# Idle-time TensorE transposes to hold the matmul clock up across the scan tail, both expert prologues and the attention tail

A Trainium2 kernel in raw Bass, reviewed for correctness before it was run.

## The reference

~~~python
import numpy as np
import jax
import jax.numpy as jnp
def _softmax(x, axis=-1):
    return jax.nn.softmax(x, axis=axis)
def _gelu(x):
    return jax.nn.gelu(x, approximate=True)
def _silu(x):
    return jax.nn.silu(x)
def _sigmoid(x):
    return jax.nn.sigmoid(x)
def _layernorm(x, axis=-1, eps=1e-05):
    m = jnp.mean(x, axis=axis, keepdims=True)
    v = jnp.var(x, axis=axis, keepdims=True)
    return (x - m) / jnp.sqrt(v + eps)
def _scatter_add(tgt, idx, src, axis=0):
    return tgt.at[idx].add(src)
def _segment_sum(src, seg, n):
    return jax.ops.segment_sum(src, seg, n)
kernel_name = 'mk_hybrid_d1_jaxref_r8_bfaee2'
def setup_inputs(seed: int=0):
    np.random.seed(seed)
    _w = jnp.asarray
    def _L0_attn_a_setup():
        import jax, jax.numpy as jnp
        import numpy as np
        B, S, HID, NH = (8, 512, 128, 16)
        D = HID // NH
        LN_EPS = 1e-05
        def _l2norm(a):
            n = jnp.sqrt(jnp.sum(a * a, axis=-1, keepdims=True))
            return a / jnp.maximum(n, 1e-12)
        key = jax.random.key(seed)
        ks = jax.random.split(key, 8)
        s = 0.02
        x = jax.random.normal(ks[0], (B, S, HID), jnp.float32)
        Wq = jax.random.normal(ks[1], (HID, NH * D), jnp.float32) * s
        Wk = jax.random.normal(ks[2], (HID, NH * D), jnp.float32) * s
        Wv = jax.random.normal(ks[3], (HID, NH * D), jnp.float32) * s
        Wbeta = jax.random.normal(ks[4], (HID, NH), jnp.float32) * s
        Wg = jax.random.normal(ks[5], (HID, NH * D), jnp.float32) * s
        Wout = jax.random.normal(ks[6], (NH * D, HID), jnp.float32) * s
        ln_g = jnp.ones((NH * D,), jnp.float32)
        ln_b = jnp.zeros((NH * D,), jnp.float32)
        return {'x': x, 'Wq': Wq, 'Wk': Wk, 'Wv': Wv, 'Wbeta': Wbeta, 'Wg': Wg, 'Wout': Wout, 'ln_g': ln_g, 'ln_b': ln_b}
    _L0_attn_a_in = _L0_attn_a_setup()
    def _L0_attn_b_setup():
        import jax, jax.numpy as jnp
        import numpy as np
        B, N, D = (4, 512, 128)
        H, F = (16, 128)
        HD = D // H
        key = jax.random.key(seed)
        k1, k2, k3, k4, k5 = jax.random.split(key, 5)
        x = jax.random.normal(k1, (B, N, D), dtype=jnp.float32)
        W_qkv = jax.random.normal(k2, (3 * D, D), dtype=jnp.float32) * np.sqrt(2.0 / D)
        proj = jax.random.normal(k3, (H, HD, F), dtype=jnp.float32) / np.sqrt(HD)
        W_out = jax.random.normal(k4, (D, D), dtype=jnp.float32) * np.sqrt(2.0 / D)
        b_out = jnp.zeros((D,), dtype=jnp.float32)
        return {'x': x, 'W_qkv': W_qkv, 'proj': proj, 'W_out': W_out, 'b_out': b_out}
    _L0_attn_b_in = _L0_attn_b_setup()
    def _L0_ffn_setup():
        import jax, jax.numpy as jnp
        import numpy as np
        import math
        N_EXP = 8
        TOP_K = 2
        CAPACITY_FACTOR = 1.25
        def _capacity(num_tokens):
            cap = math.floor(TOP_K * CAPACITY_FACTOR * num_tokens / N_EXP)
            cap += cap % 2
            return int(cap)
        key = jax.random.key(seed)
        k1, k2, k3, k4 = jax.random.split(key, 4)
        B, C, d = (4, 128, 128)
        x = jax.random.normal(k1, (B, C, d), dtype=jnp.float32)
        w_g = jax.random.normal(k2, (d, N_EXP), dtype=jnp.float32) * 0.02
        c_fc = jax.random.normal(k3, (N_EXP, d, 4 * d), dtype=jnp.float32) * 0.02
        c_proj = jax.random.normal(k4, (N_EXP, 4 * d, d), dtype=jnp.float32) * 0.02
        return {'x': x, 'w_g': w_g, 'c_fc': c_fc, 'c_proj': c_proj}
    _L0_ffn_in = _L0_ffn_setup()
    _d = {'L0_attn_a_x': _L0_attn_a_in['x'], 'L0_attn_a_Wq': _L0_attn_a_in['Wq'], 'L0_attn_a_Wk': _L0_attn_a_in['Wk'], 'L0_attn_a_Wv': _L0_attn_a_in['Wv'], 'L0_attn_a_Wbeta': _L0_attn_a_in['Wbeta'], 'L0_attn_a_Wg': _L0_attn_a_in['Wg'], 'L0_attn_a_Wout': _L0_attn_a_in['Wout'], 'L0_attn_a_ln_g': _L0_attn_a_in['ln_g'], 'L0_attn_a_ln_b': _L0_attn_a_in['ln_b'], 'L0_attn_b_W_qkv': _L0_attn_b_in['W_qkv'], 'L0_attn_b_proj': _L0_attn_b_in['proj'], 'L0_attn_b_W_out': _L0_attn_b_in['W_out'], 'L0_attn_b_b_out': _L0_attn_b_in['b_out'], 'L0_ffn_w_g': _L0_ffn_in['w_g'], 'L0_ffn_c_fc': _L0_ffn_in['c_fc'], 'L0_ffn_c_proj': _L0_ffn_in['c_proj']}
    _x0 = _d['L0_attn_a_x']
    _d['L0_attn_a_x'] = jax.random.normal(jax.random.fold_in(jax.random.key(seed), 1), (1, 2048, 128), dtype=_x0.dtype)
    del _x0
    return _d
def reference(L0_attn_a_x, L0_attn_a_Wq, L0_attn_a_Wk, L0_attn_a_Wv, L0_attn_a_Wbeta, L0_attn_a_Wg, L0_attn_a_Wout, L0_attn_a_ln_g, L0_attn_a_ln_b, L0_attn_b_W_qkv, L0_attn_b_proj, L0_attn_b_W_out, L0_attn_b_b_out, L0_ffn_w_g, L0_ffn_c_fc, L0_ffn_c_proj):
    def _L0_attn_a_ref(x, Wq, Wk, Wv, Wbeta, Wg, Wout, ln_g, ln_b):
        import jax, jax.numpy as jnp
        import numpy as np
        B, S, HID, NH = (8, 512, 128, 16)
        D = HID // NH
        LN_EPS = 1e-05
        def _l2norm(a):
            n = jnp.sqrt(jnp.sum(a * a, axis=-1, keepdims=True))
            return a / jnp.maximum(n, 1e-12)
        b, s, _ = x.shape
        nh = Wbeta.shape[1]
        d = Wq.shape[1] // nh
        q = _l2norm((x @ Wq).reshape(b, s, nh, d))
        k = _l2norm((x @ Wk).reshape(b, s, nh, d))
        v = (x @ Wv).reshape(b, s, nh, d)
        beta = jax.nn.sigmoid(x @ Wbeta)
        qT = jnp.moveaxis(q, 1, 0)
        kT = jnp.moveaxis(k, 1, 0)
        vT = jnp.moveaxis(v, 1, 0)
        bT = jnp.moveaxis(beta, 1, 0)
        state0 = jnp.zeros((b, nh, d, d), x.dtype)
        def step(state, inp):
            qt, kt, vt, bt = inp
            kk = kt[..., :, None] * kt[..., None, :]
            bb = bt[..., None, None]
            state = state * (1.0 - bb * kk) + bb * (vt[..., :, None] * kt[..., None, :])
            out_t = jnp.einsum('bhij,bhj->bhi', state, qt)
            return (state, out_t)
        _, outs = jax.lax.scan(step, state0, (qT, kT, vT, bT))
        out = jnp.moveaxis(outs, 0, 1).reshape(b, s, nh * d)
        mu = jnp.mean(out, axis=-1, keepdims=True)
        var = jnp.mean((out - mu) ** 2, axis=-1, keepdims=True)
        out = (out - mu) / jnp.sqrt(var + LN_EPS) * ln_g + ln_b
        out = out * jax.nn.silu(x @ Wg)
        return out @ Wout
    def _L0_attn_b_ref(x, W_qkv, proj, W_out, b_out):
        import jax, jax.numpy as jnp
        import numpy as np
        B, N, D = (4, 512, 128)
        H, F = (16, 128)
        HD = D // H
        b, n, d = x.shape
        qkv = x @ W_qkv.T
        q, k, v = jnp.split(qkv, 3, axis=-1)
        reshp = lambda t: t.reshape(b, n, H, HD).transpose(0, 2, 1, 3)
        q, k, v = (reshp(q), reshp(k), reshp(v))
        q_p = jax.nn.elu(jnp.einsum('bhnd,hdf->bhnf', q, proj)) + 1.0
        k_p = jax.nn.elu(jnp.einsum('bhnd,hdf->bhnf', k, proj)) + 1.0
        kv = jnp.einsum('bhnf,bhnd->bhfd', k_p, v)
        attn = jnp.einsum('bhnf,bhfd->bhnd', q_p, kv)
        k_sum = k_p.sum(axis=2)
        z = 1.0 / (jnp.einsum('bhnf,bhf->bhn', q_p, k_sum) + 1e-08)
        attn = attn * z[..., None]
        attn = attn.transpose(0, 2, 1, 3).reshape(b, n, d)
        return attn @ W_out.T + b_out
    def _L0_ffn_ref(x, w_g, c_fc, c_proj):
        import jax, jax.numpy as jnp
        import numpy as np
        import math
        N_EXP = 8
        TOP_K = 2
        CAPACITY_FACTOR = 1.25
        def _capacity(num_tokens):
            cap = math.floor(TOP_K * CAPACITY_FACTOR * num_tokens / N_EXP)
            cap += cap % 2
            return int(cap)
        B, C, d = x.shape
        T = B * C
        cap = _capacity(T)
        xt = x.reshape(T, d)
        logits = xt @ w_g
        top_v, top_i = jax.lax.top_k(logits, TOP_K)
        full = jnp.full_like(logits, -jnp.inf)
        full = full.at[jnp.arange(T)[:, None], top_i].set(top_v)
        probs = jax.nn.softmax(full, axis=-1)
        exp_mask = jax.nn.one_hot(top_i, N_EXP, dtype=jnp.int32)
        exp_mask = jnp.transpose(exp_mask, (1, 0, 2))
        exp_rank = jnp.cumsum(exp_mask.reshape(TOP_K * T, N_EXP), axis=0) - 1
        exp_rank = exp_rank.reshape(TOP_K, T, N_EXP)
        exp_mask = exp_mask * (exp_rank < cap).astype(jnp.int32)
        exp_rank = jnp.sum(exp_mask * exp_rank, axis=-1)
        exp_weights = exp_mask.astype(x.dtype) * probs[None]
        rank_oh = jax.nn.one_hot(exp_rank, cap, dtype=x.dtype)
        cb_weight = jnp.einsum('kte,ktc->tec', exp_weights, rank_oh)
        sec_mask = (cb_weight != 0).astype(x.dtype)
        exp_batches = jnp.einsum('tec,td->ecd', sec_mask, xt)
        h = jax.nn.gelu(jnp.einsum('ecd,edf->ecf', exp_batches, c_fc), approximate=False)
        exp_out = jnp.einsum('ecf,efd->ecd', h, c_proj)
        out = cb_weight.reshape(T, N_EXP * cap) @ exp_out.reshape(N_EXP * cap, d)
        return out.reshape(B, C, d)
    x = L0_attn_a_x
    x = x + _L0_attn_a_ref(_layernorm(x, axis=-1), L0_attn_a_Wq, L0_attn_a_Wk, L0_attn_a_Wv, L0_attn_a_Wbeta, L0_attn_a_Wg, L0_attn_a_Wout, L0_attn_a_ln_g, L0_attn_a_ln_b)
    x = x + _L0_ffn_ref(_layernorm(x, axis=-1), L0_ffn_w_g, L0_ffn_c_fc, L0_ffn_c_proj)
    x = x + _L0_attn_b_ref(_layernorm(x, axis=-1), L0_attn_b_W_qkv, L0_attn_b_proj, L0_attn_b_W_out, L0_attn_b_b_out)
    x = x + _L0_ffn_ref(_layernorm(x, axis=-1), L0_ffn_w_g, L0_ffn_c_fc, L0_ffn_c_proj)
    return x
_drawn_inputs = setup_inputs
def setup_inputs(seed=0):
    import zlib
    import numpy as np
    out = dict(_drawn_inputs(seed))
    spreads = {'L0_attn_a_ln_g': (1.0, 0.6), 'L0_attn_a_ln_b': (0.0, 2.0), 'L0_attn_b_b_out': (0.0, 0.1)}
    factors = {'L0_attn_a_Wv': 2.799, 'L0_attn_a_Wbeta': 23.841, 'L0_attn_b_proj': 3.14}
    for name, (base, spread) in spreads.items():
        noise = np.random.default_rng([zlib.crc32(name.encode()), seed]).standard_normal(out[name].shape)
        drawn = base * np.exp(spread * noise) if base else spread * noise
        out[name] = jnp.asarray(drawn.astype(out[name].dtype))
    for name, factor in factors.items():
        out[name] = (out[name] * factor).astype(out[name].dtype)
    return out
~~~

## The kernel before

This version passed the check below.

Parts that the change does not touch are left out, as marked.

~~~python
from contextlib import ExitStack
import concourse.bass as bass
from concourse import mybir
F32 = mybir.dt.float32
F32R = mybir.dt.float32r
BF16 = mybir.dt.bfloat16
I32 = mybir.dt.int32
ALU = mybir.AluOpType
ACT = mybir.ActivationFunctionType
AX_X = mybir.AxisListType.X
P = 128
TOK = 2048
D = 128
NT = TOK // P
H = 16
HD = D // H
EPS = 1e-5
BK = 512
NB = TOK // BK
TB = BK // P
QKVB = 3 * D + H
NSTEP = NB * HD
N_FIRST = 2
NE = 8
FF = 4 * D
NF = FF // P
CAP = 640
NS = CAP // P
HALF = CAP // 2
KT = 2 * NT
LT = KT + 2 * NT
ROW = D + 2
FAR = 65536.0
NG = 4
GH = H // NG
GR = GH * HD
STK = 3 * GR + 1
F = 128
PAIR = 2 * HD + 2
NK = 2 * NT
NQ = 8 * NB
N_SLOT = NQ + 3 * NB - 5
PUTS = ((0, 0), (1, 1), (2, 2), (3, 3), (4, 4), (4, 5), (5, 6), (5, 7))
def unit_slot(c, u):
    return 8 * c + u + max(0, c - 1) + 2 * max(0, c - 2) + (u > 4) * (c >= 1) + ((u > 3) + (u > 6)) * (c >= 2)
UNIT_AT = {unit_slot(c, u): (c, u) for c in range(NB) for u in range(8)}
OUT_AT = {unit_slot(c + 1, 4) + 1: c for c in range(NB - 1)}
ROUTE_AT = {unit_slot(c + 2, 3) + 1: c for c in range(NB - 2)}
RANK_AT = {unit_slot(c + 2, 6) + 1: c for c in range(NB - 2)}
def program(nc, x, Wq, Wk, Wv, Wbeta, Wg, Wout, ln_g, ln_b, W_qkv, proj, W_out, b_out, w_g, c_fc, c_proj, out):
    ctx = ExitStack()
    def sb(name, shape, dt=F32, stack=None):
        return (stack or ctx).enter_context(nc.sbuf_tensor(name, shape, dt))
    def sem(name):
        return ctx.enter_context(nc.semaphore(name))
    with ctx:
        ps = ctx.enter_context(nc.psum_tensor("ps", [P, 8, BK], F32))
# ... lines 58 to 87 left out
        slots_x = [nc.dram_tensor(f"slots_x{k}", [NE * CAP, ROW], F32).ap() for k in range(2)]
        chosen_y = [nc.dram_tensor(f"chosen_y{k}", [LT * P, D], F32).ap() for k in range(2)]
# ... lines 90 to 100 left out
        k_rows = nc.dram_tensor("k_rows", [NB, P, BK], F32).ap()
# ... lines 102 to 220 left out
        N_CONST = 4
# ... lines 222 to 252 left out
        def _(sp):
# ... lines 254 to 271 left out
            for c in range(NB):
# ... lines 273 to 275 left out
                for i in range(N_FIRST if c == 0 else 0, HD):
# ... lines 277 to 281 left out
                    if c == 3:
                        clear_y(0, 4 * i)
                        clear_y(0, KT + 4 * i)
            sp.dma_start(cproj_sb[:], c_proj.rearrange("e (c p) d -> p e c d", p=P)).then_inc(cproj_in, 16)
            def experts(k):
                if k == 0:
                    sp.wait_ge(xres_a, NB)
                else:
                    for c in range(NB):
                        sp.wait_ge(stk_in[c], 2 * 16 * 3 * NG)
                sp.dma_start(cfc_sb[:], c_fc.rearrange("e d f -> d e f")).then_inc(cfc_in, 16)
                if k == 0:
                    for j in range(0, LT, 4):
                        clear_y(1, j)
                sp.wait_ge(first_put, 16 * NT * (k + 1))
                for i in range(2):
                    sp.wait_ge(second_put[i], 16 * (NT // 2) * (k + 1))
                for e in range(NE):
                    b = e % 2
# ... lines 301 to 348 left out
        def _(pool):
# ... lines 350 to 405 left out
            def read_product(n):
                c, i = divmod(n, HD)
                if i == 0:
                    pool.wait_ge(q_ready, c + 1)
                pool.wait_ge(scan_done, n + 1)
                if c:
                    pool.wait_ge(out_ready, (c - 1) * 2 + i // 4 + 1)
                pool.tensor_tensor(read[:, i, :], state[:, i, :], qT[:, c % 2, :], ALU.mult).then_inc(read_ready, 1)
            def scatter(k, c, n):
# ... lines 415 to 418 left out
                if n == TB and c:
                    pool.wait_ge(second_put[(c - 1) % 2], 16 * TB * (k * NB // 2 + (c + 1) // 2))
                pool.indirect_dma_start(
                    out=slots_x[k], out_offset=bass.IndirectOffsetOnAxis(ap=put_at[:, c, kk, t:t + 1], axis=0),
                    in_=rows_x[:, kk * NT + c * TB + t, :], in_offset=None, bounds_check=NE * CAP - 1,
                    oob_is_err=False).then_inc(second_put[c % 2] if kk else first_put, 16)
            for n in range(N_FIRST, 5):
                decay_product(n)
            for n in range(NSTEP):
# ... lines 428 to 436 left out
                for late, j in PUTS:
                    b = due(n, 24 + late)
                    if b is not None:
                        scatter(0, b, j)
            read_product(NSTEP - 1)
            def experts(k):
                for c in range(NB):
                    for j in range(2 * TB):
                        if k == 0 and HD * c + 24 + PUTS[j][0] < NSTEP:
                            continue
                        if k == 1 and c == 1 and j == 0:
# ... lines 448 to 481 left out
            def inverse_root(c):
# ... lines 483 to 489 left out
                for it in range(3):
                    new = rstd[:, tt] if it == 2 else guess[:]
                    link_root(pool.tensor_tensor(y_sq[:], y, y, ALU.mult))
                    link_root(pool.tensor_tensor(y_sq[:], y_sq[:], half[:], ALU.mult))
# ... lines 494 to 508 left out
        def _(act):
# ... lines 510 to 512 left out
            act.dma_start(wall[:, 3 * D:QKVB], Wbeta).then_inc(wall_in, 16)
            def turned_x(c, bank):
                act.wait_ge(xn_turned[0], c + 1)
                copy(xnT[:, block_of(c)], ps[:, bank, :]).then_inc(xnT_ready[0], 1)
            def square(c):
                act.wait_ge(qk_mm, 2 * c + 2)
                mine = slice(0, 2) if c else slice(0, 1)
                act.activation(flat(squares[:, mine, :]), flat(ps[:, mine, :]), ACT.Square).then_inc(sq_ready, 1)
                if c:
                    act.wait_ge(k_ready, c)
                    act.wait_ge(q_ready, c)
                copy(flat(raw[:, mine, :]), flat(ps[:, mine, :])).then_inc(raw_ready, 1)
            def square_k0():
# ... lines 526 to 535 left out
            def norms(c):
                act.wait_ge(sumsq_mm, c + 2)
                if c:
                    act.activation(flat(norm[:]), ps[:, 7, 0:TB * 2 * H], ACT.Sqrt).then_inc(norm_ready, 1)
                else:
                    act.activation(norm[:, :, 0:H], halves_of(ps[:, 7, 0:TB * 2 * H])[:, :, 0, :],
                                   ACT.Sqrt).then_inc(norm_ready, 1)
            def widen(c, kinds=(1, 0)):
                for n in kinds:
                    if c == 0 and n:
                        act.wait_ge(rn_ready, 1)
                    else:
                        act.wait_ge(rn_ready, c + 2)
                    if c:
                        act.wait_ge(rep_mm, 2 * c - n)
                    copy(rwide[:, n, :, :].rearrange("p t (h d) -> p t h d", d=HD),
                         rnorm[:, :, n * H:(n + 1) * H].unsqueeze(3).broadcast_to((P, TB, H, HD))).then_inc(wide_ready, 1)
            def open_beta(c, bank):
                act.wait_ge(beta_mm, c + 1)
                act.activation(beta[:, block_of(c)], ps[:, bank, :], ACT.Sigmoid).then_inc(beta_ready, 1)
            def open_gate(c, bank):
                act.wait_ge(gate_mm, c + 1)
                act.activation(gate[:, block_of(c)], ps[:, bank, :], ACT.Silu).then_inc(gate_ready, 1)
            def one_minus(n):
                if n < N_FIRST:
                    act.wait_ge(first_made, n + 2)
                else:
                    act.wait_ge(product_ready, n - N_FIRST + 1)
                act.activation(decay[:, n % HD, :], decay[:, n % HD, :], ACT.Identity, scale=-1.0,
# ... lines 565 to 582 left out
            def ln_root(n, c, moments=None):
                act.wait_ge(ln_mv[n], tiles_past(n) + TB * (c + 1))
                var = mv[:, TB * c:TB * c + TB, 1] if moments is None else moments[:, :, 1]
                act.activation(std[:, TB * c:TB * c + TB], var, ACT.Sqrt, bias=eps_col[:]).then_inc(ln_std[n], 1)
            def ln_rows(n, c):
                if n == 4 and c < NB - 1:
                    act.wait_ge(root_ready, c + 1)
                else:
                    act.wait_ge(ln_shift[n], shifts_past(n) + (c + 1 if n == 2 else 1))
                if n == 4 and c == 0:
                    act.wait_ge(first_put, 16 * NT)
                    for i in range(2):
                        act.wait_ge(second_put[i], 16 * (NT // 2))
                for t in range(TB * c, TB * c + TB):
                    act.activation(rows_x[:, t, 0:D], xres[:, t, :], ACT.Identity, scale=rstd[:, t:t + 1],
                                   bias=shift[:, t:t + 1]).then_inc(ln_out[n], 1)
            def second_rows(n, c):
                act.wait_ge(ln_out[n], tiles_past(n) + TB * (c + 1))
                copy(rows_x[:, NT + TB * c:NT + TB * c + TB, 0:D],
                     rows_x[:, TB * c:TB * c + TB, 0:D]).then_inc(rows_made, 1)
            def turned_rows(n, c, bank):
                act.wait_ge(xn_turned[n], blocks_past(n) + c + 1)
                copy(xnT[:, block_of(c)], ps[:, bank, :]).then_inc(xnT_ready[n], 1)
            def stack_proj():
                act.wait_ge(proj_in, 16 * 3 * GH)
# ... lines 608 to 661 left out
            open_beta(1, 5)
            for n in range(NSTEP + 10 + HD):
                if n + 2 < NSTEP:
                    one_minus(n + 2)
                if n == 0:
# ... lines 667 to 749 left out
            def copy_at(c, gp):
# ... lines 751 to 753 left out
                copy(at_sb[:, c % 2, gp, :], ps[:, 6 + gp, :]).then_inc(at_ready, 1)
            def copy_attT(c, bank):
                act.wait_ge(att_turned, c + 1)
                if c:
                    act.wait_ge(o2_mm, c)
                copy(attT[:], ps[:, bank, :]).then_inc(attT_ready, 1)
            act.wait_ge(mixed, NB)
            for g in range(NK + 2):
# ... lines 762 to 790 left out
        def _(dve):
# ... lines 792 to 822 left out
            def unit_k(c):
# ... lines 824 to 829 left out
                if c:
                    dve.wait_ge(beta_put, c)
                dve.tensor_tensor(bkT[:, c % 2, :], kT[:, c % 2, :], ps[:, 2, :] if c else beta[:, block_of(c)],
                                  ALU.mult).then_inc(bk_ready, 1)
                dve.wait_ge(bk_ready, c + 1)
            def unit_q(c):
                dve.wait_ge(rep_mm, 2 * c + 2)
                if c >= 2:
                    dve.wait_ge(read_ready, HD * (c - 1))
                dve.tensor_tensor(qT[:, c % 2, :], raw[:, 0, :], ps[:, 0, :], ALU.mult).then_inc(q_ready, 1)
            def low_v(c):
                dve.wait_ge(vhi_ready, c + 1)
# ... lines 842 to 877 left out
            def ln_stats(n, c, moments=None):
                for t in range(TB * c, TB * c + TB):
                    dve.bn_stats(stats[:, t, :], xres[:, t, :]).then_inc(ln_stat[n], 1)
                for t in range(TB * c, TB * c + TB):
                    dve.wait_ge(ln_stat[n], tiles_past(n) + t + 1)
                    dve.bn_aggr(mv[:, t, :] if moments is None else moments[:, t % TB, :],
                                stats[:, t, :]).then_inc(ln_mv[n], 1)
            def ln_scale(n, c, moments=None):
                tt = slice(TB * c, TB * c + TB)
                mean = mv[:, tt, 0] if moments is None else moments[:, :, 0]
                done = blocks_past(n) + (c + 1 if n < 4 else 1)
                dve.wait_ge(ln_std[n], done)
                dve.reciprocal(rstd[:, tt], std[:, tt]).then_inc(ln_rstd[n], 1)
# ... lines 891 to 947 left out
            small = lambda n: ps[:, 5, 2 * P * (n > 0) + TB * NE * n:2 * P * (n > 0) + TB * NE * (n + 1)].rearrange(
                "p (t e) -> p t e", e=NE)
            for n in range(NSTEP + 10 + HD):
                if n < NSTEP:
                    update(n)
                    scan(n)
# ... lines 954 to 1012 left out
            def mix(k, n, c):
# ... lines 1014 to 1016 left out
                dve.tensor_tensor(rows, rows, flat(last_got[:, n, TB * c:TB * c + TB, :]),
                                  ALU.add).then_inc(mixed if n else mix_base, 1)
            def experts(k):
                def turned_in(e):
# ... lines 1021 to 1027 left out
                for e in range(NE):
# ... lines 1029 to 1042 left out
                    if e < NE - 2:
                        dve.tensor_copy(y_to[:, b, :], xe[:, b, :, D].bitcast(I32)).then_inc(y_to_ready, 1)
                    else:
                        dve.tensor_copy(ids_f[:], xe[:, b, :, D].bitcast(I32)).then_inc(id_step, 1)
                        dve.wait_ge(id_step, 3 * (2 * k + b) + 1)
# ... lines 1048 to 1110 left out
            def divide(c, gp):
# ... lines 1112 to 1127 left out
                ins.then_inc(att_ready, 1)
            def add_b(c, bank):
                dve.wait_ge(o2_mm, c + 1)
                dve.wait_ge(bias_added, c + 1)
                rows = flat(xres[:, c * TB:(c + 1) * TB, :])
                dve.tensor_tensor(rows, ps[:, bank, :], rows, ALU.add).then_inc(xres_b, 1)
                dve.wait_ge(xres_b, c + 1)
            for g in range(NK + 2):
# ... lines 1136 to 1139 left out
            for a_ in range(2):
                cols = slice((HD + 1) * a_, (HD + 1) * (a_ + 1))
                dve.tensor_copy(kvl[:, :, a_, :, cols], heads[:, :, a_, :, cols]).then_inc(kvl_ready, 1)
            logits_in = lambda bank: ps[:, bank, 0:TB * NE].rearrange("p (t e) -> p t e", e=NE)
            ranks_in = lambda bank: ps[:, bank, P:2 * P].rearrange("p (r t e) -> p r t e", r=4, e=NE)
            for n in range(2, N_SLOT):
                if n in UNIT_AT:
# ... lines 1147 to 1153 left out
                    add_b(OUT_AT[n], pair_of(n).start + 1)
                    ln_stats(4, OUT_AT[n])
                elif n in ROUTE_AT:
                    choose(1, ROUTE_AT[n], logits_in(pair_of(n).start + 1), ranked[:], lg2[:])
                elif n in RANK_AT:
                    locate(1, RANK_AT[n], ranks_in(pair_of(n).start), place[:])
            divide(NB - 1, 1)
            choose(1, NB - 2, logits_in(1), ranked[:], lg2[:])
            add_b(NB - 1, 3)
            ln_stats(4, NB - 1)
            locate(1, NB - 2, ranks_in(4), place[:])
            ln_scale(4, NB - 1)
            choose(1, NB - 1, logits_in(1), ranked[:], lg2[:])
            locate(1, NB - 1, ranks_in(4), place[:])
            experts(1)
            for c in range(2, NB):
                mix_early(1, c)
            for n in range(2):
                for c in range(NB):
                    mix(1, n, c)
        @block.tensor
        def _(pe):
            def mm(o, lhsT, rhs, start=True, stop=True, **kw):
                return pe.matmul(o, lhsT, rhs, start=start, stop=stop, **kw)
            def turn_x(c, bank):
                for t in range(TB * c, TB * c + TB):
                    pe.wait_ge(ln_out[0], t + 1)
                    ins = pe.transpose(ps[:, bank, (t % TB) * P:(t % TB + 1) * P], xn[:, t, :], ident[:])
                ins.then_inc(xn_turned[0], 1)
            def project_qk(c):
                project_k(c)
                project_q(c)
            def project_k(c):
                if c:
                    pe.wait_ge(k_ready, c)
                mm(ps[:, 1, :], wall[:, D:2 * D], xnT[:, block_of(c)]).then_inc(qk_mm, 1)
            def project_q(c):
                if c:
                    pe.wait_ge(q_ready, c)
                mm(ps[:, 0, :], wall[:, 0:D], xnT[:, block_of(c)]).then_inc(qk_mm, 1)
            def project_v(c):
                if c == 1:
                    pe.wait_ge(vlo_ready, 1)
                if c >= 2:
                    pe.wait_ge(bk_ready, c)
                mm(ps[:, 2, :], wall[:, 2 * D:3 * D], xnT[:, block_of(c)]).then_inc(v_mm, 1)
            def project_beta(c, bank):
                pe.wait_ge(xnT_ready[0], c + 1)
                mm(ps[:, bank, :], wbeta[:], xnT[:, block_of(c)]).then_inc(beta_mm, 1)
            def project_gate(c, bank):
                mm(ps[:, bank, :], wgate[:], xnT[:, block_of(c)]).then_inc(gate_mm, 1)
            def sum_squares(c):
                pe.wait_ge(sq_ready, c + 2)
# ... lines 1207 to 1210 left out
                for t in range(TB):
                    for n in range(2 if c else 1):
                        ins = mm(ps[:, 7, (2 * t + n) * H:(2 * t + n + 1) * H], squares[:, n, t * P:(t + 1) * P], head_of[:])
                ins.then_inc(sumsq_mm, 1)
# ... lines 1215 to 1219 left out
            def expand(c, kinds=(1, 0)):
                for n in kinds:
                    pe.wait_ge(raw_ready, 1 if c == 0 and n else c + 2)
                    pe.wait_ge(wide_ready, 2 * c + 2 - n)
                    for t in range(TB):
                        ins = pe.transpose(ps[:, n, t * P:(t + 1) * P], rwide[:, n, t, :], ident[:])
                    ins.then_inc(rep_mm, 1)
            def repeat_v(n):
# ... lines 1228 to 1242 left out
            def turn_o(c):
# ... lines 1244 to 1248 left out
                for t in range(TB):
                    ins = pe.transpose(ps[:, 7, t * P:(t + 1) * P], oT[:, t * P:(t + 1) * P], ident[:])
                ins.then_inc(o_turned, 1)
            def turn_n(c):
# ... lines 1253 to 1255 left out
                for t in range(TB):
                    ins = pe.transpose(ps[:, 5, t * P:(t + 1) * P], otok[:, t, :], ident[:])
                ins.then_inc(n_turned, 1)
            def out_a(c):
# ... lines 1260 to 1262 left out
                ins.then_inc(y_mm, 1)
            def turn_rows(n, c, bank):
                for t in range(TB * c, TB * c + TB):
                    pe.wait_ge(ln_out[n], tiles_past(n) + t + 1)
                    ins = pe.transpose(ps[:, bank, (t % TB) * P:(t % TB + 1) * P], rows_x[:, t, 0:D], ident[:])
                ins.then_inc(xn_turned[n], 1)
            def logits(n, c, bank):
                pe.wait_ge(xnT_ready[n], blocks_past(n) + c + 1)
                for t in range(TB * c, TB * c + TB):
                    ins = mm(ps[:, bank, (t % TB) * NE:(t % TB + 1) * NE], xnT[:, t * P:(t + 1) * P], wg_sb[:])
                ins.then_inc(logit_mm, 1)
            def rank(k, c, bank):
                out = ps[:, bank, P:2 * P].rearrange("p (r t e) -> p r t e", r=4, e=NE)
                ch = chosen[:, c, :, :, :].rearrange("p k e t -> p k t e")
                up = upto[:, c, :, :, :].rearrange("p k e t -> p k t e")
                twice = lambda ap: ap.unsqueeze(1).broadcast_to((P, 2, TB, NE))
                if k == 0 or c:
                    pe.wait_ge(chosen_ready, k * NB + c + (k == 0))
                mm(out, ones_bf[:], base_share[:].unsqueeze(2).broadcast_to((P, 4, TB, NE)), stop=False)
                for b in range(c):
                    first, second = (upto[:, b, kk, :, TB - 1] for kk in range(2))
                    mm(out[:, 0:3, :, :], ones_bf[:], first.unsqueeze(1).unsqueeze(2).broadcast_to((P, 3, TB, NE)),
                       start=False, stop=False)
                    mm(out[:, 2, :, :], ones_bf[:], second.unsqueeze(1).broadcast_to((P, TB, NE)), start=False, stop=False)
                    mm(out[:, 3, :, :], minus_bf[:], second.unsqueeze(1).broadcast_to((P, TB, NE)), start=False, stop=False)
                pe.wait_ge(chosen_ready, k * NB + c + 1)
                mm(out[:, 0:2, :, :], ones_bf[:], twice(up[:, 0, :, :]), start=False, stop=False)
                mm(out[:, 2, :, :], ones_bf[:], up[:, 1, :, :], start=False, stop=False)
                mm(out[:, 2, :, :], ones_bf[:], up[:, 0, TB - 1:TB, :].broadcast_to((P, TB, NE)), start=False, stop=False)
                mm(out[:, 3, :, :], minus_bf[:], up[:, 1, :, :], start=False, stop=False)
                mm(out[:, 0:2, :, :], before_bf[:], twice(ch[:, 0, :, :]), start=False, stop=False)
                mm(out[:, 2, :, :], before_bf[:], ch[:, 1, :, :], start=False, stop=False)
                mm(out[:, 3, :, :], after_bf[:], ch[:, 1, :, :], start=False).then_inc(rank_mm, 1)
            def experts(k):
                pe.wait_ge(cproj_in, 16)
                pe.wait_ge(cfc_in, 16 * (k + 1))
                def turn_in(e):
                    b = e % 2
                    s = k * NE + e
                    pe.wait_ge(xe_in[b], 16 * (s // 2 + 1))
                    if s:
                        pe.wait_ge(xeT_ready, s)
                    for i in range(NS):
                        ins = pe.transpose(ps[:, i // TB, (i % TB) * P:(i % TB + 1) * P], xe[:, b, i, 0:D], ident[:])
                    ins.then_inc(xe_turned, 1)
                turn_in(0)
                for e in range(NE):
                    b = e % 2
                    s = k * NE + e
                    pe.wait_ge(xeT_ready, s + 1)
                    for f in range(NF):
                        if s * NF + f >= 2:
                            pe.wait_ge(h_ready, s * NF + f - 1)
                        for a_ in range(2):
                            ins = mm(ps[:, 2 + 2 * (f % 2) + a_, 0:HALF], cfc_sb[:, e, f * P:(f + 1) * P],
                                     xeT[:, b, a_ * HALF:(a_ + 1) * HALF])
                        ins.then_inc(h_mm, 1)
                    if e + 1 < NE:
                        turn_in(e + 1)
                    for n, (i0, i1) in enumerate(row_parts(s)):
                        if s and n < 2:
                            pe.wait_ge(ye_ready, parts_past(s) - 1 + n)
                        for i in range(i0, i1):
                            for f in range(NF):
                                if i == 0:
                                    pe.wait_ge(h_ready, s * NF + f + 1)
                                ins = mm(ps[:, bank_of(s, n), (i - i0) * P:(i - i0 + 1) * P],
                                         hT[:, b, f, i * P:(i + 1) * P], cproj_sb[:, e, f, :],
                                         start=f == 0, stop=f == NF - 1)
                        ins.then_inc(ye_mm, 1)
            pe.wait_ge(const_made, N_CONST)
            for _ in range(0):
                pe.transpose(ps[:, 7, 0:P], ident[:], ident[:])
            turn_x(0, 5)
            pe.wait_ge(wall_in, 16 * 4)
            pe.wait_ge(wbeta_ready, 1)
            project_beta(0, 6)
            project_k(0)
            sum_squares_k0()
            project_v(0)
            project_q(0)
            expand(0, (1,))
            pe.wait_ge(beta_ready, 1)
            pe.wait_ge(k_ready, 1)
            pe.wait_ge(sel_made, 1)
            mm(ps[:, 6, :], sel_f[:, 0, :], kT[:, 0, :]).then_inc(vrep_ready, 1)
            pe.wait_ge(const_made, 9)
            pe.wait_ge(sel_made, 2)
            repeat_v(0)
            sum_squares(0)
            turn_x(1, 5)
            pe.wait_ge(first_made, 2)
            mm(ps[:, 6, :], sel_f[:, 1, :], kT[:, 0, :]).then_inc(vrep_ready, 1)
            expand(0, (0,))
            repeat_v(1)
            project_beta(1, 5)
            for n in range(NSTEP + 10 + HD):
                if 1 < n + 1 < NSTEP:
                    repeat_v(n + 1)
                if n == 1:
                    project_k(1)
                if n == 1:
                    project_q(1)
                if n == 1:
                    project_v(1)
                if n == 1:
                    sum_squares(1)
                if n == 1:
                    pe.wait_ge(beta_ready, 2)
                    turn_x(2, 5)
                if n == 1:
                    turn_x(3, 6)
                if n == 3:
                    expand(1)
                if n == 2:
                    project_beta(2, 5)
                if n == 2:
                    project_beta(3, 6)
                if n == 4:
                    pe.wait_ge(w_in, 16 * 6)
                    pe.wait_ge(beta_ready, 3)
                    project_gate(0, 5)
                if 4 < n < 4 + NB:
                    pe.wait_ge(gate_ready, n - 4)
                    project_gate(n - 4, 5)
                if n == 4:
                    pe.wait_ge(norm_ready, 3)
                    pe.wait_ge(wnat_in, 32)
                    for j in range(4):
                        ins = pe.transpose(ps[:, 7, j * D:(j + 1) * D], wnat[:, j, :], ident[:])
                    ins.then_inc(wT_mm, 1)
                b = due(n, -8, 2)
                if b is not None:
                    project_v(b)
                b = due(n, 16)
                if b is not None:
                    logits(2, b, 5)
                b = due(n, 8)
                if b is not None:
                    sum_heads(b, 1)
                b = due(n, -7, 2)
                if b is not None:
                    expand(b)
                b = due(n, 17)
                if b is not None:
                    rank(0, b, 5)
                b = due(n, 9)
                if b is not None:
                    if b == 0:
                        pe.wait_ge(wT_ready, 4)
                    turn_o(b)
                b = due(n, 11)
                if b is not None:
                    if b == 0:
                        pe.wait_ge(gate_ready, NB)
                    turn_n(b)
                b = due(n, 13)
                if b is not None:
                    out_a(b)
                b = due(n, HD + -3)
                if b is not None and b:
                    sum_heads(b, 0)
                if n == 6:
                    pe.wait_ge(beta_ready, NB)
                    sum_heads(0, 0)
                b = due(n, -11, 2)
                if b is not None:
                    project_qk(b)
                b = due(n, -10, 2)
                if b is not None:
                    sum_squares(b)
                b = due(n, 15)
                if b is not None:
                    turn_rows(2, b, 5)
            experts(0)
            def turn_chunk(c):
                if c >= 2:
                    pe.wait_ge(xnT_ready[3], NB + c - 1)
                for t in range(TB * c, TB * c + TB):
                    pe.wait_ge(ln_out[3], NT + t + 1)
                    ins = pe.transpose(ps[:, c % 2, (t % TB) * P:(t % TB + 1) * P], xn[:, t, :], ident[:])
                ins.then_inc(xn_turned[3], 1)
            def project(c):
                cc = slice(c * BK, (c + 1) * BK)
                pe.wait_ge(xnT_ready[3], NB + c + 1)
                if c >= 2:
                    pe.wait_ge(v2_ready, c - 1)
                for t in range(TB * c, TB * c + TB):
                    ins = mm(ps[:, 2 + c % 2, (t % TB) * P:(t % TB + 1) * P], xnT[:, t * P:(t + 1) * P], wvT[:])
                ins.then_inc(v2_mm, 1)
                if c >= 2:
                    pe.wait_ge(klo2_ready, c - 1)
                mm(ps[:, 4 + c % 2, :], wkT[:], xnT[:, cc]).then_inc(k2_mm, 1)
                if c >= 2:
                    pe.wait_ge(qlo2_ready, c - 1)
                mm(ps[:, 6 + c % 2, :], wqT[:], xnT[:, cc]).then_inc(q2_mm, 1)
            turn_chunk(0)
            for c in range(NB):
                project(c)
                if c + 1 < NB:
                    turn_chunk(c + 1)
            def key_features(s):
                t, gp = divmod(s, 2)
                c = t // TB
                pe.wait_ge(stk_in[c], 16 * 3 * NG)
                if s >= 3:
                    pe.wait_ge(f_ready, s - 2)
                for gm in range(2):
                    ins = mm(ps[:, 2 * (s % 3) + gm, :], stk[:, c, 2 * gp + gm, (t % TB) * P:(t % TB + 1) * P],
                             pstk[:, 2 * gp + gm, :])
                ins.then_inc(f_mm, 1)
            def two_heads(u):
                gp, j = divmod(u, 4)
                a_, half = divmod(j, 2)
                return [(gp, a_, 2 * half + x) for x in range(2)]
            def query_features(n):
                c, u = UNIT_AT[n]
                pe.wait_ge(stk_in[c], 2 * 16 * 3 * NG)
                for x, (gp, a_, cg) in enumerate(two_heads(u)):
                    g, w = divmod(8 * gp + 2 * cg + a_, GH)
                    ins = mm(ps[:, pair_of(n).start + x, :], pstk[:, g, w * F:(w + 1) * F], stk[:, c, g, :])
# ... lines 1484 to 1500 left out
            for _ in range(24):
                pe.transpose(ps[:, 7, 0:P], xn[:, 0, :], ident[:])
            for s in range(NK):
                if s + 3 < NK:
                    key_features(s + 3)
                else:
                    pe.wait_ge(*freed(s - NK))
                    query_features(s + 3 - NK)
                key_values(s)
            pe.wait_ge(kv_copied, 1)
            for gp in range(2):
                for a_ in range(2):
                    n = 2 * gp + a_
                    ins = pe.transpose(ps[:, 6, n * P:(n + 1) * P], kv_sb[:, gp, a_ * F:(a_ + 1) * F], ident[:])
            ins.then_inc(kv_turned, 1)
            def attend(v):
# ... lines 1517 to 1527 left out
            def turn_at(c, gp):
                pe.wait_ge(at_ready, 2 * c + gp + 1)
                for t in range(TB):
                    ins = pe.transpose(ps[:, 6 + gp, t * P:(t + 1) * P], at_sb[:, c % 2, gp, t * P:(t + 1) * P], ident[:])
                ins.then_inc(at_turned, 1)
            def turn_att(c, bank):
                pe.wait_ge(att_ready, 2 * c + 2)
                for t in range(TB):
                    ins = pe.transpose(ps[:, bank, t * P:(t + 1) * P], att[:, c % 2, t, :], ident[:])
                ins.then_inc(att_turned, 1)
            def out_b(c, bank):
                pe.wait_ge(attT_ready, c + 1)
                for t in range(TB):
                    ins = mm(ps[:, bank, t * P:(t + 1) * P], attT[:, t * P:(t + 1) * P], woT[:])
                ins.then_inc(o2_mm, 1)
            for n in range(N_SLOT):
# ... lines 1544 to 1547 left out
                    out_b(OUT_AT[n + 2], pair_of(n + 2).start + 1)
                if n + 2 in ROUTE_AT:
                    logits(4, ROUTE_AT[n + 2], pair_of(n + 2).start + 1)
                if n in UNIT_AT:
                    c, u = UNIT_AT[n]
                    pe.wait_ge(f_ready, NK + 8 * c + u + 1)
                    if c == 0 and u == 1:
                        pe.wait_ge(kvl_ready, 2)
                    if u % 2:
                        attend(8 * c + u)
                    if u == 1 and c:
                        turn_at(c - 1, 1)
                    if u == 5:
                        turn_at(c, 0)
                if n + 3 in OUT_AT:
                    pe.wait_ge(*freed(n))
                    turn_att(OUT_AT[n + 3], pair_of(n + 3).start)
                if n + 3 in ROUTE_AT:
                    pe.wait_ge(*freed(n))
                    turn_rows(4, ROUTE_AT[n + 3], pair_of(n + 3).start)
                if n + 3 in RANK_AT:
                    pe.wait_ge(*freed(n))
                    rank(1, RANK_AT[n + 3], pair_of(n + 3).start)
            pe.wait_ge(f_ready, NK + NQ)
            turn_rows(4, NB - 2, 0)
            turn_at(NB - 1, 1)
            logits(4, NB - 2, 1)
            turn_att(NB - 1, 2)
            out_b(NB - 1, 3)
            rank(1, NB - 2, 4)
            turn_rows(4, NB - 1, 0)
            pe.wait_ge(logit_used, 2 * NB - 1)
            logits(4, NB - 1, 1)
            pe.wait_ge(rank_used, 2 * NB - 1)
            rank(1, NB - 1, 4)
            experts(1)
_INS = ["L0_attn_a_x", "L0_attn_a_Wq", "L0_attn_a_Wk", "L0_attn_a_Wv", "L0_attn_a_Wbeta", "L0_attn_a_Wg",
        "L0_attn_a_Wout", "L0_attn_a_ln_g", "L0_attn_a_ln_b", "L0_attn_b_W_qkv", "L0_attn_b_proj",
        "L0_attn_b_W_out", "L0_attn_b_b_out", "L0_ffn_w_g", "L0_ffn_c_fc", "L0_ffn_c_proj"]
def kernel(**inputs):
    import numpy as np
    import concourse.bacc as bacc
    from concourse.bass_utils import run_bass_kernel_spmd
    nc = bacc.Bacc("TRN2", target_bir_lowering=False, num_devices=1)
    arrays, args = {}, []
    for name in _INS:
        a = np.ascontiguousarray(inputs[name])
        arrays["in_" + name] = a
        args.append(nc.dram_tensor("in_" + name, a.shape, mybir.dt.from_np(a.dtype), kind="ExternalInput").ap())
    out = nc.dram_tensor("out_0", (1, TOK, D), F32, kind="ExternalOutput").ap()
    program(nc, *args, out)
    r = run_bass_kernel_spmd(nc, [arrays], core_ids=[0])
    return r.results[0]["out_0"]
~~~

## The change

The change fills TensorE's idle stretches with throwaway identity transposes, so that the array's clock gate stays open and the real matmuls that follow run at full rate. A helper `keep_warm(times, bank)` writes to a PSUM bank nobody is using. In the expert prologue the bursts are paced by the arrival of the last chunk's scatter DMAs on `second_put[1]` and `first_put`. The weight waits move behind the first `turn_in`, so that transposing can start before the weights arrive.

~~~diff
--- before.py
+++ after.py
@@ -1174,8 +1174,11 @@
         @block.tensor
         def _(pe):
             def mm(o, lhsT, rhs, start=True, stop=True, **kw):
                 return pe.matmul(o, lhsT, rhs, start=start, stop=stop, **kw)
+            def keep_warm(times, bank):
+                for _ in range(times):
+                    pe.transpose(ps[:, bank, 0:P], ident[:], ident[:])
             def turn_x(c, bank):
                 for t in range(TB * c, TB * c + TB):
                     pe.wait_ge(ln_out[0], t + 1)
                     ins = pe.transpose(ps[:, bank, (t % TB) * P:(t % TB + 1) * P], xn[:, t, :], ident[:])
@@ -1293,10 +1296,8 @@
                 mm(out[:, 0:2, :, :], before_bf[:], twice(ch[:, 0, :, :]), start=False, stop=False)
                 mm(out[:, 2, :, :], before_bf[:], ch[:, 1, :, :], start=False, stop=False)
                 mm(out[:, 3, :, :], after_bf[:], ch[:, 1, :, :], start=False).then_inc(rank_mm, 1)
             def experts(k):
-                pe.wait_ge(cproj_in, 16)
-                pe.wait_ge(cfc_in, 16 * (k + 1))
                 def turn_in(e):
                     b = e % 2
                     s = k * NE + e
                     pe.wait_ge(xe_in[b], 16 * (s // 2 + 1))
@@ -1304,9 +1305,19 @@
                         pe.wait_ge(xeT_ready, s)
                     for i in range(NS):
                         ins = pe.transpose(ps[:, i // TB, (i % TB) * P:(i % TB + 1) * P], xe[:, b, i, 0:D], ident[:])
                     ins.then_inc(xe_turned, 1)
+                idle = 5 if k else 1
+                keep_warm(25 if k else 25, idle)
+                for t in range(1, TB + 1):
+                    pe.wait_ge(second_put[1], 16 * (TB * (2 * k + 1) + t))
+                    keep_warm(9 if k else 9, idle)
+                for t in range(1, TB + 1):
+                    pe.wait_ge(first_put, 16 * (NT * (k + 1) - TB + t))
+                    keep_warm((9 if k else 9) if t < TB else (22 if k else 22), idle)
                 turn_in(0)
+                pe.wait_ge(cproj_in, 16)
+                pe.wait_ge(cfc_in, 16 * (k + 1))
                 for e in range(NE):
                     b = e % 2
                     s = k * NE + e
                     pe.wait_ge(xeT_ready, s + 1)
@@ -1358,8 +1369,11 @@
             project_beta(1, 5)
             for n in range(NSTEP + 10 + HD):
                 if 1 < n + 1 < NSTEP:
                     repeat_v(n + 1)
+                if n == NSTEP - 1:
+                    pe.wait_ge(q_ready, NB)
+                    keep_warm(18, 1)
                 if n == 1:
                     project_k(1)
                 if n == 1:
                     project_q(1)
@@ -1396,8 +1410,10 @@
                     project_v(b)
                 b = due(n, 16)
                 if b is not None:
                     logits(2, b, 5)
+                    if b == NB - 1:
+                        keep_warm(20, 1)
                 b = due(n, 8)
                 if b is not None:
                     sum_heads(b, 1)
                 b = due(n, -7, 2)
@@ -1410,16 +1426,22 @@
                 if b is not None:
                     if b == 0:
                         pe.wait_ge(wT_ready, 4)
                     turn_o(b)
+                    if b == NB - 1:
+                        keep_warm(28, 1)
                 b = due(n, 11)
                 if b is not None:
                     if b == 0:
                         pe.wait_ge(gate_ready, NB)
                     turn_n(b)
+                    if b == NB - 1:
+                        keep_warm(8, 1)
                 b = due(n, 13)
                 if b is not None:
                     out_a(b)
+                    if b == NB - 1:
+                        keep_warm(30, 1)
                 b = due(n, HD + -3)
                 if b is not None and b:
                     sum_heads(b, 0)
                 if n == 6:
@@ -1433,8 +1455,10 @@
                     sum_squares(b)
                 b = due(n, 15)
                 if b is not None:
                     turn_rows(2, b, 5)
+                    if b == NB - 1:
+                        keep_warm(6, 1)
             experts(0)
             def turn_chunk(c):
                 if c >= 2:
                     pe.wait_ge(xnT_ready[3], NB + c - 1)
@@ -1455,8 +1479,9 @@
                 mm(ps[:, 4 + c % 2, :], wkT[:], xnT[:, cc]).then_inc(k2_mm, 1)
                 if c >= 2:
                     pe.wait_ge(qlo2_ready, c - 1)
                 mm(ps[:, 6 + c % 2, :], wqT[:], xnT[:, cc]).then_inc(q2_mm, 1)
+            keep_warm(88, 3)
             turn_chunk(0)
             for c in range(NB):
                 project(c)
                 if c + 1 < NB:
@@ -1568,17 +1593,21 @@
                 if n + 3 in RANK_AT:
                     pe.wait_ge(*freed(n))
                     rank(1, RANK_AT[n + 3], pair_of(n + 3).start)
             pe.wait_ge(f_ready, NK + NQ)
+            keep_warm(8, 5)
             turn_rows(4, NB - 2, 0)
             turn_at(NB - 1, 1)
             logits(4, NB - 2, 1)
             turn_att(NB - 1, 2)
             out_b(NB - 1, 3)
             rank(1, NB - 2, 4)
+            keep_warm(26, 5)
             turn_rows(4, NB - 1, 0)
+            keep_warm(4, 5)
             pe.wait_ge(logit_used, 2 * NB - 1)
             logits(4, NB - 1, 1)
+            keep_warm(16, 5)
             pe.wait_ge(rank_used, 2 * NB - 1)
             rank(1, NB - 1, 4)
             experts(1)
 _INS = ["L0_attn_a_x", "L0_attn_a_Wq", "L0_attn_a_Wk", "L0_attn_a_Wv", "L0_attn_a_Wbeta", "L0_attn_a_Wg",
~~~

## The check

The check is the build for the chip, then a run in the instruction-level simulator with its race detector on. The run must end, and the outputs must be finite and agree with the reference within bounds. The ways it can end:

A. it passes
B. a data race: two accesses to the same memory (SBUF, PSUM or DRAM) that nothing orders, a PSUM bank conflict among them
C. a semaphore race: a wait that different increments can meet, or an increment or clear that is not ordered with a wait and can change what the wait sees
D. deadlock or hang: instructions wait on each other for ever, whether the build finds the cycle, the simulator stops, or the run times out
E. NaN or inf turns up in an output or on the way
F. wrong values: finite, but they differ from the reference by more than the check allows
G. a read of memory that was never written or still holds another tile's data, or an access out of bounds
H. the build refuses the kernel: no space, an operand or instruction that the hardware rules do not allow, or a check of the builder such as low-precision accumulation
I. the chip stops the program with an error

## The review, before the run

**Bank 1, scan tail and `experts(0)`.** Bank 1 holds the k projection and its expanded norms. ACT reads it in `square`, and DVE reads it when it makes k. `project_k` guards bank 1 with `k_ready` alone, so it appears to have no other user. The new `pe.wait_ge(q_ready, NB)` at `n == NSTEP - 1` waits for the fourth q. DVE makes k of chunk 3 before q of chunk 3, so k of chunk 3 should be finished by then. The other bursts of the loop on bank 1 come at n = 33, 35, 37, 39 and 40, all after that wait. The visible work there uses banks 5 and 7, with bank 6 implied by the `beta_ready` wait before `sum_heads(0, 0)`. `out_a`'s bank is not shown. Safe on the visible evidence.

**Bank 5, attention tail and `experts(1)`.** Slot 38 is the last unit, and slot 36, unit 6 of chunk 3, is the last slot to use pair 2, banks 4 and 5. `pe.wait_ge(f_ready, NK + NQ)` covers its readers. The tail then uses banks 0 to 4 and 7. Safe.

**Bank 3, `keep_warm(88, 3)`.** This burst has no wait of its own. The last expert waits for `h_ready` up to `s * NF + f + 1` for every f, so the gelu reads of banks 2 to 5 are done. What remains is whether `bank_of` puts a late part of the last expert in bank 3, and that line is not shown. Parts with `n >= 2` carry no wait, so they lie outside the normal two banks. This is a small risk of a PSUM race.

**Moved waits.** `cproj_in` and `cfc_in` still precede the first use of `cfc_sb` and `cproj_sb`. `turn_in(0)` needs only `xe_in`, `xeT_ready` and banks 0 and 1. Safe.

**Deadlock.** Chunk 3's scatters need `rank(k, NB - 1, ...)`, which TensorE issues before `experts(k)`. The counts can be reached:
- `second_put[1]` gets chunks 1 and 3, so 8 DMAs per pass. The last wait is 16·(4·(2k+1)+4) = 128(k+1).
- `first_put` ends at 16·16(k+1).

**Operands and numerics.** An fp32 identity transpose into 128 columns of one bank has the same form as transposes already present. Nothing reads the results, and no accumulation group is open in the chosen banks.

**Semaphore values in the prologue, least trusted.** `pe.wait_ge(second_put[1], 16 * (TB * (2 * k + 1) + t))` runs for t = 1 to 4. For k = 0 the values are 80, 96, 112 and 128. Chunk 1 contributed 64. The next 64 come from four indirect DMAs of chunk 3, which Pool issues with no wait on one another's completion. The value 80 can be met by any one of the four, or by partial increments of several. Only 128 names a definite set.

The same holds for `first_put` at 208, 224 and 240. No earlier wait in Pool's scatter path is on `first_put`.

The Trainium skill's DMA page says DMAs on one queue do not complete in order, and that a shared semaphore's intermediate value does not identify which transfer landed.

The visible older waits on these semaphores use closed totals: `16 * NT * (k + 1)`, `16 * (NT // 2) * (k + 1)`, and Pool's own `16 * TB * (...)`. Splitting `second_put` by chunk parity looks meant to stop a neighbouring chunk's in-flight increments from meeting that Pool wait. The new partial waits lack that protection. They only pace dummy work, so no value is at risk, but a checker of semaphore waits need not know that. If it treats one Pool queue as completing in order, the code passes.

Chances: A 0.31, B 0.08, C 0.54, D 0.02, E 0.01, F 0.01, G 0.01, H 0.01, I 0.01.

Forecast: C

## The result

The version failed with a semaphore race.

~~~text
SemaphoreRace: PE (I-4219) waits for semaphore $188 second_put1 >= 80, which can be met by Pool (I-657) (incremented it to 16), Pool (I-660) (incremented it to 32), Pool (I-663) (incremented it to 48), Pool (I-666) (incremented it to 64), Pool (I-711) (incremented it to 80) and also by Pool (I-657) (incremented it to 16), Pool (I-660) (incremented it to 32), Pool (I-663) (incremented it to 48), Pool (I-666) (incremented it to 64), Pool (I-720) (incremented it to 128): on hardware the wait may pass after either.
~~~

## The repair

A later version passed the same check. Against the failing version:

~~~diff
--- before.py
+++ after.py
@@ -1301,25 +1301,23 @@
                     b = e % 2
                     s = k * NE + e
                     pe.wait_ge(xe_in[b], 16 * (s // 2 + 1))
                     if s:
                         pe.wait_ge(xeT_ready, s)
                     for i in range(NS):
                         ins = pe.transpose(ps[:, i // TB, (i % TB) * P:(i % TB + 1) * P], xe[:, b, i, 0:D], ident[:])
                     ins.then_inc(xe_turned, 1)
                 idle = 5 if k else 1
-                keep_warm(25 if k else 25, idle)
-                for t in range(1, TB + 1):
-                    pe.wait_ge(second_put[1], 16 * (TB * (2 * k + 1) + t))
-                    keep_warm(9 if k else 9, idle)
-                for t in range(1, TB + 1):
-                    pe.wait_ge(first_put, 16 * (NT * (k + 1) - TB + t))
-                    keep_warm((9 if k else 9) if t < TB else (22 if k else 22), idle)
+                keep_warm(78 if k else 68, idle)
+                pe.wait_ge(second_put[1], 16 * (NT // 2) * (k + 1))
+                keep_warm(34 if k else 34, idle)
+                pe.wait_ge(first_put, 16 * NT * (k + 1))
+                keep_warm(20 if k else 20, idle)
                 turn_in(0)
                 pe.wait_ge(cproj_in, 16)
                 pe.wait_ge(cfc_in, 16 * (k + 1))
                 for e in range(NE):
                     b = e % 2
                     s = k * NE + e
                     pe.wait_ge(xeT_ready, s + 1)
                     for f in range(NF):
                         if s * NF + f >= 2:
@@ -1480,18 +1478,21 @@
                 if c >= 2:
                     pe.wait_ge(qlo2_ready, c - 1)
                 mm(ps[:, 6 + c % 2, :], wqT[:], xnT[:, cc]).then_inc(q2_mm, 1)
             keep_warm(88, 3)
             turn_chunk(0)
             for c in range(NB):
                 project(c)
                 if c + 1 < NB:
                     turn_chunk(c + 1)
+                    if c:
+                        pe.wait_ge(v2_ready, c)
+                    keep_warm(4, 2 + (c + 1) % 2)
             def key_features(s):
                 t, gp = divmod(s, 2)
                 c = t // TB
                 pe.wait_ge(stk_in[c], 16 * 3 * NG)
                 if s >= 3:
                     pe.wait_ge(f_ready, s - 2)
                 for gm in range(2):
                     ins = mm(ps[:, 2 * (s % 3) + gm, :], stk[:, c, 2 * gp + gm, (t % TB) * P:(t % TB + 1) * P],
                              pstk[:, 2 * gp + gm, :])
~~~

## Which parts matter

Each of these was run through the same check:

- only the part of the repair at lines 1310 to 1316 (from `keep_warm(25 if k else 25, idle)`) of the failing version: passed the check
- only the part of the repair at lines 1489 to 1489 (from `def key_features(s):`) of the failing version: failed with a semaphore race, as before

## Why

The fault is in the paced prologue of TensorE's `experts(k)`. Its first loop runs `pe.wait_ge(second_put[1], 16 * (TB * (2 * k + 1) + t))` for t = 1 to 4. With k = 0 and TB = 4 the thresholds are 80, 96, 112 and 128. The message names the first of them, `second_put1 >= 80`.

`scatter` raises `second_put[c % 2]` by 16 for each second-choice DMA, so `second_put[1]` collects chunks 1 and 3, four DMAs each. Chunk 1 takes it to 64. These are I-657, I-660, I-663 and I-666 in the message, which took it to 16, 32, 48 and 64.

Those four are settled before chunk 3's second puts are issued. After its own second puts, chunk 2 executes `pool.wait_ge(second_put[(c - 1) % 2], 16 * TB * (k * NB // 2 + (c + 1) // 2))`. For c = 2 and k = 0 that is a wait on `second_put[1]` for 64. This is why both lists in the message begin with the same four instructions.

Chunk 3's four DMAs then carry the counter from 64 to 128. I-711 takes it to 80 in issue order, so it is the first. I-720 takes it to 128, so it is the fourth. Chunk 3's own Pool wait is on `second_put[0]` and comes after its four second puts. No printed line makes one of the four wait for another's completion. If I-720 lands first, the counter also reads 80. The wait therefore does not say which scatter it saw, and the tool reports that.

96 and 112 have the same shape by arithmetic. Only 128 needs all eight increments. The second loop has the same form on `first_put`, at 208, 224 and 240 for k = 0, with 256 as the closed total. The message does not reach those waits, so whether they would be reported on their own is not shown.

The first hunk of the repair removes the fault. Both loops become one wait each on a closed total: `16 * (NT // 2) * (k + 1)`, which is 128 then 256, and `16 * NT * (k + 1)`, which is 256 then 512. Every increment issued so far is needed to reach such a value, so only one set can meet it. That hunk alone passed the check. It cures the ambiguity rather than hiding it. The cost is coarser pacing, which the new counts 78 or 68, 34 and 20 replace with fixed bursts.

The second hunk adds short bursts and a `v2_ready` wait to the `project` loop. Alone it failed with a semaphore race as before, and the first hunk passed without it, so it is no part of the cure.

The other bursts of the change, including `keep_warm(88, 3)`, and the moved `cproj_in` and `cfc_in` waits stay in the passing version unaltered. They are not the cause.

The evidence does not settle whether fixing only the `second_put[1]` loop would have passed. It also does not settle whether the checker models partial increments of one DMA. The message speaks only of whole ones.

## On a chip

The ambiguity is real on a chip: by the Trainium skill's page "DMA: Bandwidth & Descriptors", a DMA's engines finish independently, and an intermediate value of a shared semaphore does not tell which bytes have landed. By the code it would do no harm to values here, because the partial waits only pace throwaway transposes into bank 1 or 5, and the real data is guarded by SP's waits on the full totals and by `xe_in`. A chip run is not shown.

## The review in hindsight

The forecast was right. The deciding step was to put numbers to the thresholds, 80, 96, 112 and 128, and to set them against four Pool DMAs that do not wait for one another: "The value 80 can be met by any one of the four". The message shows this for two of the four, I-711 and I-720, and the repair, which waits on 128 alone and passes, agrees with "Only 128 names a definite set."

There is one small gap. "Chunk 1 contributed 64" was stated without showing that those increments were settled before chunk 3's. Chunk 2's Pool wait, which works out to `second_put[1]` at 64, closes that point, and the two lists in the message agree with it.

The doubt over whether the checker takes one Pool queue as completing in order kept A at 0.31. The result shows that it does not. The worry about `keep_warm(88, 3)` and `bank_of` is closed by the passing version, which keeps that burst unchanged.

## What to carry to other kernels

When several DMAs in flight share one semaphore and do not wait for one another, check that a wait's value needs every increment of theirs that can have been issued by the time the wait passes, later ones from other engines included; a value in between can be met by different DMAs, even when all come from one queue. A wait that merely paces dummy work is held to the same rule as one that guards data. For any new wait on an existing DMA semaphore, list the DMAs that may be outstanding and ask whether exactly one set of them can reach the threshold.
